# A change to a kernel

A Trainium2 kernel in raw Bass. Each change is traced through the code before it is run; then its result is given, and at the end why.

## The inputs

From the reference program:

~~~python
kernel_name = 'mk_perceiver_d1_seqx_r2_a2e981'
~~~

The reference program's inputs, by name, type and shape:

~~~text
x: float32 [2, 128, 2048]
ctx_4096: float32 [2, 2048, 2048]
L0_xattn_x1_scale: float32 [1]
L0_xattn_x1_zp: float32 [1]
L0_xattn_x2_scale: float32 [1]
L0_xattn_x2_zp: float32 [1]
L0_attn_attn_qkvw: float32 [2048, 6144]
L0_attn_attn_qkvb: float32 [6144]
L0_attn_attn_ow: float32 [2048, 2048]
L0_attn_attn_ob: float32 [2048]
L0_ffn_W_base: float32 [2048, 2048]
L0_ffn_b_base: float32 [2048]
L0_ffn_W_router: float32 [8, 2048]
L0_ffn_A: float32 [8, 16, 2048]
L0_ffn_B: float32 [8, 2048, 16]
~~~

## The kernel

This version passes the check below. Parts that the changes do not touch are left out, as marked.

~~~python
import concourse.bass as bass
from concourse import mybir
from contextlib import ExitStack
B, T, D = 2, 128, 2048
P = 128
HEADS, HD = 32, 64
EXPERTS, RANK = 8, 16
LORA_SCALING = 32.0 / RANK
EPS = 1e-5
KT = D // P
COLS = 512
CH = D // COLS
PIECES = 4
KP = KT // PIECES
PIECE = KP * COLS
GROUPS = 4
TILES = 4
AW = EXPERTS * RANK + EXPERTS
SCALE = HD ** -0.5
ROUND = 1.5 * 2.0 ** 23
QMAX, QMID = 255.0, 128.0
CTX_PIECES = B * CH * PIECES
OW0, BASE0, LORA = 12, 16, 17
WEIGHT_CHUNKS = 21
def perceiver_layer(nc, x_in, ctx_pieces, quant_in, qkv_pieces, qk_bias_in, v_bias_in, ow_pieces, ob_in,
                    base_pieces, base_bias_in, aw_pieces, expert_b_in, out):
    fp32, f32r, bf16, u32 = mybir.dt.float32, mybir.dt.float32r, mybir.dt.bfloat16, mybir.dt.uint32
    ALU = mybir.AluOpType
    ACT = mybir.ActivationFunctionType
    AX = mybir.AxisListType
    ctx = ExitStack()
    with ctx:
        def sb(name, shape, dt=fp32):
            return ctx.enter_context(nc.sbuf_tensor(name, shape, dt))
        def sem(name):
            return ctx.enter_context(nc.semaphore(name))
        x = sb("x", [P, B, D])
        xT_hi = sb("xT_hi", [P, KT, B * T], f32r)
        xT_lo = sb("xT_lo", [P, KT, B * T], f32r)
        attT_hi = sb("attT_hi", [P, KT, B * T], f32r)
        attT_lo = sb("attT_lo", [P, KT, B * T], f32r)
        raw = sb("raw", [P, PIECES, PIECE])
        w_hi = sb("w_hi", [P, PIECES, PIECE], f32r)
        w_lo = sb("w_lo", [P, PIECES, PIECE], f32r)
        group = sb("group", [P, 3, 1024])
        qT = group[:, 0, :].rearrange("p (t n) -> p t n", t=TILES)
        kT = group[:, 1, :].rearrange("p (t n) -> p t n", t=TILES)
        v = group[:, 2, :].rearrange("p (b n) -> p b n", b=B)
        xn = group[:, 0:2, :].rearrange("p a n -> p (a n)")
        xq = group[:, 2, :].bitcast(bf16)
        soft = sb("soft", [P, 4, COLS])
        probs = soft[:, 0:2, :]
        probsT = soft[:, 2:4, :]
        xqT = soft[:, :, :].rearrange("p a n -> p (a n)").bitcast(bf16).rearrange(
            "p (b k t) -> p b k t", b=B, k=KT)
        h_part = soft[:, 0, :]
        h = soft[:, 1, :]
        hwT = soft[:, 2, 0:B * T].rearrange("p (b t) -> p b t", b=B)
        rows = sb("rows", [P, 2, D])
        ctx_q = rows[:, :, :].rearrange("p a n -> p (a n)").bitcast(bf16).rearrange(
            "p (s n) -> p s n", s=PIECES)
        expert_b = rows[:, 1, :]
        col_term = sb("col_term", [P, COLS])
        ident = sb("ident", [P, P])
        ident_bf = sb("ident_bf", [P, P], bf16)
        ones_bf = sb("ones_bf", [P, P], bf16)
        qk_bias = sb("qk_bias", [P, 2 * KT])
        quant = sb("quant", [P, 4])
        inv_s1, inv_s2, off1, off2, s12, col_scale, off12 = (sb(n, [P, 1]) for n in (
            "inv_s1", "inv_s2", "off1", "off2", "s12", "col_scale", "off12"))
        row_term = sb("row_term", [P, B])
        row_sum = sb("row_sum", [P, B])
        stats = sb("stats", [P, B, CH, 6])
        mean_var = sb("mean_var", [P, B, 2])
        var_eps, root, inv_root, better, rstd, xq_scale, xq_bias = (sb(n, [P, B]) for n in (
            "var_eps", "root", "inv_root", "better", "rstd", "xq_scale", "xq_bias"))
        row_max, neg_max, exp_sum, inv_sum = (sb(n, [P, 4, TILES]) for n in (
            "row_max", "neg_max", "exp_sum", "inv_sum"))
        expert_ids = sb("expert_ids", [P, EXPERTS])
        top_prob, route_exp, route_prob, one_hot, combine = (sb(n, [P, B, EXPERTS]) for n in (
            "top_prob", "route_exp", "route_prob", "one_hot", "combine"))
        top_id = sb("top_id", [P, B, EXPERTS], u32)
        top_idf = sb("top_idf", [P, B, EXPERTS])
        route_max, route_sum, route_inv, top2_sum, top2_inv = (sb(n, [P, B]) for n in (
            "route_max", "route_sum", "route_inv", "top2_sum", "top2_inv"))
        top2_weight = sb("top2_weight", [P, B, 2])
        ps = ctx.enter_context(nc.psum_tensor("ps", [P, 8, COLS], fp32))
        SET_A, SET_B = 0, 2
        SCORES, PROBST, ATT = 4, 6, 7
        x_in_done = [sem(f"x_in_done{b}") for b in range(B)]
        quant_in_done = sem("quant_in_done")
        qk_bias_done = sem("qk_bias_done")
        ctx_in = [sem(f"ctx_in{j}") for j in range(PIECES)]
        weights_in = [sem(f"weights_in{j}") for j in range(PIECES)]
        row_in = [sem(f"row_in{i}") for i in range(2)]
        constants = sem("constants")
        ident_zero = sem("ident_zero")
        setup = sem("setup")
        quant_ready = sem("quant_ready")
        root_arg, root_done = sem("root_arg"), sem("root_done")
        xq_affine = sem("xq_affine")
        xq_scaled = sem("xq_scaled")
        xq_ready = sem("xq_ready")
        xq_summed = sem("xq_summed")
        xq_turned = sem("xq_turned")
        xqT_ready = sem("xqT_ready")
        ctx_scaled = sem("ctx_scaled")
        ctx_rounded = sem("ctx_rounded")
        ctx_quantised = sem("ctx_quantised")
        ctx_used = sem("ctx_used")
        col_ready = sem("col_ready")
        x1_sum = sem("x1_sum")
        x1_ready = sem("x1_ready")
        x1_stats = sem("x1_stats")
        normalised = sem("normalised")
        xn_turned = sem("xn_turned")
        xT_hi_ready = sem("xT_hi_ready")
        xT_ready = sem("xT_ready")
        w_hi_ready = sem("w_hi_ready")
        w_ready = sem("w_ready")
        w_used = sem("w_used")
        m0_done = sem("m0_done")
        qk_stored = sem("qk_stored")
        v_stored = sem("v_stored")
        scored = sem("scored")
        max_ready, neg_max_ready = sem("max_ready"), sem("neg_max_ready")
        exp_ready = sem("exp_ready")
        inv_sum_ready = sem("inv_sum_ready")
        probs_ready = sem("probs_ready")
        probs_turned = sem("probs_turned")
        probsT_ready = sem("probsT_ready")
        att_done = sem("att_done")
        att_hi_ready = sem("att_hi_ready")
        att_ready = sem("att_ready")
        bias_added = sem("bias_added")
        x2_ready = sem("x2_ready")
        x2_stats = sem("x2_stats")
        h_part_ready = sem("h_part_ready")
        h_ready = sem("h_ready")
        route_exps = sem("route_exps")
        route_arg = sem("route_arg")
        route = sem("route")
        hw_ready = sem("hw_ready")
        hw_turned = sem("hw_turned")
        hwT_ready = sem("hwT_ready")
        out_summed = sem("out_summed")
        out_ready = sem("out_ready")
        stored = sem("stored")
        block = ctx.enter_context(nc.Block())
        def columns(n):
            return bass.ds(n * COLS, COLS)
        @block.sync
        def _(sp):
            sp.dma_start(quant[:, :], quant_in.partition_broadcast(P)).then_inc(quant_in_done, 16)
            sp.dma_start(x[:, 0, :], x_in[0, :, :]).then_inc(x_in_done[0], 16)
            def ctx_piece(c, j, first=False):
                if not first:
                    sp.wait_ge(ctx_quantised, (c - 1) * PIECES + j + 1)
                sp.dma_start(raw[:, j, :], ctx_pieces[c, j, :, :]).then_inc(ctx_in[j], 16)
            for j in range(PIECES):
                ctx_piece(0, j, first=True)
            sp.dma_start(x[:, 1, :], x_in[1, :, :]).then_inc(x_in_done[1], 16)
            sp.dma_start(qk_bias[:, :], qk_bias_in).then_inc(qk_bias_done, 16)
            with sp.Fori(1, B * CH) as c:
                for j in range(PIECES):
                    ctx_piece(c, j)
            def weight_piece(source, c, w, j):
                sp.wait_ge(w_ready, (w - 1) * PIECES + j + 1)
                width = source.shape[-1]
                sp.dma_start(raw[:, j, 0:width], source[c, j, :, :]).then_inc(weights_in[j], 16)
            for j in range(PIECES):
                sp.wait_ge(ctx_quantised, CTX_PIECES - PIECES + j + 1)
                sp.dma_start(raw[:, j, :], qkv_pieces[0, j, :, :]).then_inc(weights_in[j], 16)
            with sp.Fori(1, OW0) as c:
                for j in range(PIECES):
                    weight_piece(qkv_pieces, c, c, j)
            with sp.Fori(0, CH) as c:
                for j in range(PIECES):
                    weight_piece(ow_pieces, c, c + OW0, j)
            for j in range(PIECES):
                weight_piece(base_pieces, 0, BASE0, j)
            for j in range(PIECES):
                weight_piece(aw_pieces, 0, LORA, j)
            with sp.Fori(1, CH) as c:
                for j in range(PIECES):
                    weight_piece(base_pieces, c, c + LORA, j)
            for c in range(CH):
                for b in range(B):
                    sp.wait_ge(out_ready, 2 * c + b + 1)
                    sp.dma_start(out[b, :, c * COLS:(c + 1) * COLS], x[:, b, c * COLS:(c + 1) * COLS])\
                      .then_inc(stored, 16)
            sp.wait_ge(stored, 16 * CH * B)
        @block.gpsimd
        def _(pool):
            pool.memset(ident_bf[:, :], 0.0).then_inc(ident_zero, 1)
            pool.memset(ident[:, :], 0.0).then_inc(ident_zero, 1)
            pool.memset(ones_bf[:, :], 1.0).then_inc(constants, 1)
            for e in range(EXPERTS):
                ins = pool.memset(expert_ids[:, e:e + 1], float(e))
            ins.then_inc(constants, 1)
            pool.wait_ge(ident_zero, 2)
            for m in (ident_bf, ident):
                pool.affine_select(out=m[:, :], in_=m[:, :], compare_op=ALU.not_equal, fill=1.0, base=0,
                                   pattern=[[-1, P]], channel_multiplier=1).then_inc(constants, 1)
            pool.wait_ge(ctx_used, CTX_PIECES)
            pool.dma_start(rows[:, 0, :], v_bias_in.partition_broadcast(P)).then_inc(row_in[0], 16)
            pool.dma_start(rows[:, 1, :], ob_in.partition_broadcast(P)).then_inc(row_in[1], 16)
            pool.wait_ge(row_in[1], 16)
            for b in range(B):
                pool.wait_ge(normalised, b + 1)
                pool.tensor_tensor(x[:, b, :], x[:, b, :], rows[:, 1, :], ALU.add).then_inc(bias_added, 1)
            pool.wait_ge(bias_added, B)
            pool.dma_start(expert_b, expert_b_in).then_inc(row_in[1], 16)
            pool.wait_ge(v_stored, GROUPS)
            pool.dma_start(rows[:, 0, :], base_bias_in.partition_broadcast(P)).then_inc(row_in[0], 16)
            pool.wait_ge(row_in[0], 32)
            for b in range(B):
                pool.wait_ge(normalised, B + b + 1)
                pool.tensor_tensor(x[:, b, :], x[:, b, :], rows[:, 0, :], ALU.add).then_inc(bias_added, 1)
        @block.scalar
        def _(act):
            def ln_root(k, b):
                act.wait_ge(root_arg, k)
                act.activation(root[:, b:b + 1], var_eps[:, b:b + 1], ACT.Sqrt).then_inc(root_done, 1)
            def xq_scale_shift(b):
                act.wait_ge(xq_affine, b + 1)
                if b:
                    act.wait_ge(xq_summed, b)
                act.activation(xn, x[:, b, :], ACT.Identity, scale=xq_scale[:, b:b + 1],
                               bias=xq_bias[:, b:b + 1]).then_inc(xq_scaled, 1)
            def xq_sums(b):
                act.wait_ge(xq_ready, b + 1)
                act.activation(xn, xq, ACT.Copy, accum_out=row_sum[:, b:b + 1]).then_inc(xq_summed, 1)
            def xq_copies(b):
                for i in range(2):
                    act.wait_ge(xq_turned, 2 * b + i + 1)
                    act.activation(xqT[:, b, 8 * i:8 * i + 8, :].rearrange("p k t -> p (k t)"),
                                   ps[:, 4 + 2 * b + i, :].bitcast(bf16), ACT.Copy).then_inc(xqT_ready, 1)
            def ctx_scale(c, j):
                act.wait_ge(ctx_in[j], 16 * (c + 1))
                act.activation(raw[:, j, :], raw[:, j, :], ACT.Identity, scale=inv_s2[:, 0:1],
                               bias=quant[:, 3:4]).then_inc(ctx_scaled, 1)
            def ctx_columns(b, n):
                c = b * CH + n
                act.wait_ge(ctx_used, PIECES * (c + 1))
                if not (b == 0 and isinstance(n, int) and n == 0):
                    act.wait_ge(x1_sum, c)
                act.activation(col_term[:, :], ps[:, bass.ds(2 * n + 1, 1), :].rearrange("p a n -> p (a n)"),
                               ACT.Identity, scale=col_scale[:, 0:1],
                               bias=row_term[:, b:b + 1]).then_inc(col_ready, 1)
            def xT_round(k, b):
                for i in range(4):
                    act.wait_ge(xn_turned, k + i + 1)
                    act.activation(xT_hi[:, 4 * i:4 * i + 4, b * T:(b + 1) * T],
                                   ps[:, 4 + i, :].rearrange("p (k t) -> p k t", k=4), ACT.Copy)\
                       .then_inc(xT_hi_ready, 1)
            def ctx_chunk(b, n):
                ctx_scale(b * CH + n, 0)
                ctx_scale(b * CH + n, 1)
                ctx_columns(b, n - 1)
                ctx_scale(b * CH + n, 2)
                ctx_scale(b * CH + n, 3)
            ln_root(1, 0)
            xq_scale_shift(0)
            ctx_scale(0, 0)
            xq_copies(0)
            for j in range(1, PIECES):
                ctx_scale(0, j)
            xq_sums(0)
            ln_root(2, 1)
            ctx_scale(1, 0)
            ctx_scale(1, 1)
            xq_scale_shift(1)
            act.wait_ge(quant_ready, 2)
            ctx_columns(0, 0)
            ctx_scale(1, 2)
            ctx_scale(1, 3)
            xq_sums(1)
            xq_copies(1)
            with act.Fori(2, CH) as n:
                ctx_chunk(0, n)
            act.wait_ge(quant_ready, 3)
            ctx_scale(CH, 0)
            ctx_scale(CH, 1)
            ctx_columns(0, CH - 1)
            ctx_scale(CH, 2)
            ctx_scale(CH, 3)
            ln_root(3, 0)
            ctx_chunk(1, 1)
            xT_round(0, 0)
            with act.Fori(2, CH) as n:
                ctx_chunk(1, n)
            def split(w, j, used=None, width=PIECE):
                act.wait_ge(weights_in[j], 16 * (w + 1))
                if used is not None:
                    act.wait_ge(w_used, used)
                if width == PIECE:
                    dst, src = w_hi[:, j, :], raw[:, j, :]
                else:
                    dst = w_hi[:, j, 0:2 * width].rearrange("p (k c) -> p k c", k=KP)[:, :, 0:AW]
                    src = raw[:, j, 0:width].rearrange("p (k c) -> p k c", k=KP)
                act.activation(dst, src, ACT.Copy).then_inc(w_hi_ready, 1)
            def split_next(w, j):
                split(w + 1, j, PIECES * w + j + 1)
            def store_qk(which, g, w, guard=None):
                act.wait_ge(w_used, PIECES * (w + 1))
                if guard is not None:
                    act.wait_ge(*guard)
                dst, first = (qT, SET_A) if which == 0 else (kT, SET_B)
                for t in range(TILES):
                    ins = act.activation(dst[:, t, :], ps[:, first + t // 2, 256 * (t % 2):256 * (t % 2) + 256],
                                         ACT.Identity, bias=qk_bias[:, bass.ds(which * KT + g * TILES + t, 1)])
                ins.then_inc(qk_stored, 1)
            def exps(g, q):
                act.wait_ge(neg_max_ready, 4 * g + q + 1)
                if q >= 2:
                    act.wait_ge(probs_turned, 4 * g + q - 1)
                for t in range(TILES):
                    ins = act.activation(probs[:, q % 2, t * T:(t + 1) * T],
                                         ps[:, SCORES + q % 2, t * T:(t + 1) * T], ACT.Exp, scale=SCALE,
                                         bias=neg_max[:, q, t:t + 1], accum_out=exp_sum[:, q, t:t + 1])
                ins.then_inc(exp_ready, 1)
            def copy_probsT(g, q):
                act.wait_ge(probs_turned, 4 * g + q + 1)
                if q >= 2:
                    act.wait_ge(att_done, 2 * g + 1)
                act.activation(probsT[:, q % 2, :], ps[:, PROBST, :], ACT.Copy).then_inc(probsT_ready, 1)
            def att_round(g, b):
                act.wait_ge(att_done, 2 * g + b + 1)
                act.activation(attT_hi[:, bass.ds(g * TILES, TILES), b * T:(b + 1) * T],
                               ps[:, ATT, :].rearrange("p (t n) -> p t n", t=TILES), ACT.Copy)\
                   .then_inc(att_hi_ready, 1)
            split(0, 0)
            ctx_columns(1, CH - 1)
            split(0, 1)
            ln_root(4, 1)
            split(0, 2)
            split(0, 3)
            xT_round(4, 1)
            act.wait_ge(qk_bias_done, 16)
            for j in range(PIECES):
                split_next(0, j)
            for j in range(PIECES - 1):
                split_next(1, j)
            store_qk(0, 0, 1, (xn_turned, 8))
            split_next(1, 3)
            for j in range(PIECES - 1):
                split_next(2, j)
            store_qk(1, 0, 2)
            split_next(2, 3)
            def attention_1(g, w):
                exps(g, 0)
                exps(g, 1)
                split_next(w, 0)
                copy_probsT(g, 0)
                exps(g, 2)
                split_next(w, 1)
                copy_probsT(g, 1)
                exps(g, 3)
                split_next(w, 2)
                att_round(g, 0)
                copy_probsT(g, 2)
            with act.Fori(1, GROUPS) as g:
                wq = 3 * g
                attention_1(g - 1, wq)
                store_qk(0, g, wq, (scored, 4 * g))
                split_next(wq, 3)
                copy_probsT(g - 1, 3)
                split_next(wq + 1, 0)
                att_round(g - 1, 1)
                split_next(wq + 1, 1)
                split_next(wq + 1, 2)
                store_qk(1, g, wq + 1)
                split_next(wq + 1, 3)
                for j in range(PIECES):
                    split_next(wq + 2, j)
            attention_1(GROUPS - 1, OW0)
            copy_probsT(GROUPS - 1, 3)
            att_round(GROUPS - 1, 1)
            split(OW0 + 1, 3, PIECES * OW0 + 6)
            for w in (OW0 + 1, OW0 + 2):
                for j in range(PIECES):
                    split_next(w, j)
            ln_root(5, 0)
# ... lines 385 to 408 left out
        def _(dve):
            steps = [0]
            def step(ins):
                steps[0] += 1
                ins.then_inc(setup, 1)
                dve.wait_ge(setup, steps[0])
            def ln_start(k, b):
                step(dve.bn_aggr(mean_var[:, b, :], stats[:, b, :, :].rearrange("p c s -> p (c s)")))
                dve.tensor_scalar(var_eps[:, b:b + 1], mean_var[:, b, 1:2], EPS, None, ALU.add)\
                   .then_inc(root_arg, 1)
            def ln_finish(k, b):
                dve.wait_ge(root_done, k)
                s = slice(b, b + 1)
                step(dve.reciprocal(inv_root[:, s], root[:, s]))
                step(dve.tensor_scalar(better[:, s], var_eps[:, s], inv_root[:, s], root[:, s], ALU.mult, ALU.add))
                step(dve.tensor_scalar(better[:, s], better[:, s], 0.5, None, ALU.mult))
                step(dve.reciprocal(rstd[:, s], better[:, s]))
            def normalise(b):
                dve.tensor_scalar(xn, x[:, b, :], mean_var[:, b, 0:1], rstd[:, b:b + 1], ALU.subtract, ALU.mult)\
                   .then_inc(normalised, 1)
            def quant_terms():
                dve.wait_ge(quant_in_done, 16)
                dve.reciprocal(inv_s1[:, :], quant[:, 0:1])
                dve.tensor_scalar(off1[:, :], quant[:, 1:2], -1.0, QMID, ALU.mult, ALU.add)
                dve.tensor_scalar(off2[:, :], quant[:, 3:4], -1.0, QMID, ALU.mult, ALU.add)
                step(dve.tensor_tensor(s12[:, :], quant[:, 0:1], quant[:, 2:3], ALU.mult))
                step(dve.tensor_tensor(off12[:, :], s12[:, :], off2[:, :], ALU.mult))
                dve.tensor_tensor(col_scale[:, :], s12[:, :], off1[:, :], ALU.mult)
                dve.reciprocal(inv_s2[:, :], quant[:, 2:3]).then_inc(quant_ready, 1)
            def to_integers(dst, a):
                return dve.tensor_scalar(dst, a, ROUND, ROUND + QMID, ALU.add, ALU.subtract)
            def cut(a):
                return dve.tensor_scalar(a, a, -QMID, QMAX - QMID, ALU.max, ALU.min)
            def ln1_start(b):
                dve.wait_ge(x_in_done[b], 16)
                for n in range(CH):
                    ins = dve.bn_stats(stats[:, b, n, :], x[:, b, n * COLS:(n + 1) * COLS])
                step(ins)
                ln_start(b + 1, b)
            def ln1_affine(b):
                ln_finish(b + 1, b)
                s = slice(b, b + 1)
                step(dve.tensor_scalar(xq_scale[:, s], rstd[:, s], inv_s1[:, 0:1], None, ALU.mult))
                step(dve.tensor_scalar(xq_bias[:, s], xq_scale[:, s], mean_var[:, b, 0:1], -1.0, ALU.mult, ALU.mult))
                dve.tensor_scalar(xq_bias[:, s], xq_bias[:, s], quant[:, 1:2], None, ALU.add).then_inc(xq_affine, 1)
            def ln1_quantise(b):
                dve.wait_ge(xq_scaled, b + 1)
                if b:
                    dve.wait_ge(xq_turned, 2)
                step(to_integers(xq, xn))
                cut(xq).then_inc(xq_ready, 1)
            quant_terms()
            ln1_start(0)
            ln1_affine(0)
            ln1_quantise(0)
            def ctx_round(c, j, first):
                dve.wait_ge(ctx_scaled, PIECES * c + j + 1)
                if not first:
                    dve.wait_ge(ctx_used, PIECES * (c - 1) + j + 1)
                to_integers(ctx_q[:, j, :], raw[:, j, :]).then_inc(ctx_rounded, 1)
            def ctx_cut(c, j):
                dve.wait_ge(ctx_rounded, PIECES * c + j + 1)
                cut(ctx_q[:, j, :]).then_inc(ctx_quantised, 1)
            def ctx_pair(c, j, first=False):
                ctx_round(c, j, first)
                ctx_round(c, j + 1, first)
                ctx_cut(c, j)
                ctx_cut(c, j + 1)
            def x1_update(b, n):
                c = b * CH + n
                dve.wait_ge(col_ready, c + 1)
                dve.scalar_tensor_tensor(out=col_term[:, :],
                                         in0=ps[:, bass.ds(2 * n, 1), :].rearrange("p a n -> p (a n)"),
                                         scalar=s12[:, 0:1], in1=col_term[:, :], op0=ALU.mult, op1=ALU.add)\
                   .then_inc(x1_sum, 1)
                dve.wait_ge(x1_sum, c + 1)
                dve.tensor_tensor(x[:, b, columns(n)], x[:, b, columns(n)], col_term[:, :], ALU.add)\
                   .then_inc(x1_ready, 1)
                dve.wait_ge(x1_ready, c + 1)
                dve.bn_stats(stats[:, b, bass.ds(n, 1), :].rearrange("p a s -> p (a s)"), x[:, b, columns(n)])\
                   .then_inc(x1_stats, 1)
            def row_terms(b):
                dve.wait_ge(xq_summed, b + 1)
                step(dve.tensor_scalar(row_term[:, b:b + 1], off1[:, :], float(D), row_sum[:, b:b + 1],
                                       ALU.mult, ALU.add))
                dve.tensor_scalar(row_term[:, b:b + 1], row_term[:, b:b + 1], off12[:, 0:1], None,
                                  ALU.mult).then_inc(quant_ready, 1)
            def ctx_chunk(b, n):
                ctx_pair(b * CH + n, 0)
                x1_update(b, n - 1)
                ctx_pair(b * CH + n, 2)
            ctx_pair(0, 0, first=True)
            ctx_pair(0, 2, first=True)
            row_terms(0)
            ln1_start(1)
            ctx_pair(1, 0)
            ln1_affine(1)
            x1_update(0, 0)
            ctx_pair(1, 2)
            ln1_quantise(1)
            row_terms(1)
            with dve.Fori(2, CH) as n:
                ctx_chunk(0, n)
            ctx_pair(CH, 0)
            x1_update(0, CH - 1)
            dve.wait_ge(x1_stats, CH)
            ln_start(3, 0)
            ctx_pair(CH, 2)
            ln_finish(3, 0)
            dve.wait_ge(xq_turned, 2 * B)
            normalise(0)
            def xT_rest(k, b):
                for i in range(4):
                    dve.wait_ge(xT_hi_ready, k + i + 1)
                    part = xT_hi[:, 4 * i:4 * i + 4, b * T:(b + 1) * T].bitcast(fp32)
                    dve.tensor_tensor(xT_lo[:, 4 * i:4 * i + 4, b * T:(b + 1) * T],
                                      ps[:, 4 + i, :].rearrange("p (k t) -> p k t", k=4), part,
                                      ALU.subtract).then_inc(xT_ready, 1)
            ctx_chunk(1, 1)
            xT_rest(0, 0)
            with dve.Fori(2, CH) as n:
                ctx_chunk(1, n)
            def split(w, j, width=PIECE):
                dve.wait_ge(w_hi_ready, PIECES * w + j + 1)
                if width == PIECE:
                    dst, src, hi = w_lo[:, j, :], raw[:, j, :], w_hi[:, j, :].bitcast(fp32)
                else:
                    both = w_hi[:, j, 0:2 * width].rearrange("p (k c) -> p k c", k=KP)
                    dst, hi = both[:, :, AW:2 * AW], both[:, :, 0:AW].bitcast(fp32)
                    src = raw[:, j, 0:width].rearrange("p (k c) -> p k c", k=KP)
                dve.tensor_tensor(dst, src, hi, ALU.subtract).then_inc(w_ready, 1)
            split(0, 0)
            x1_update(1, CH - 1)
            dve.wait_ge(x1_stats, 2 * CH)
            ln_start(4, 1)
            split(0, 1)
            ln_finish(4, 1)
            dve.wait_ge(xn_turned, 4)
            normalise(1)
            split(0, 2)
            split(0, 3)
            xT_rest(4, 1)
            def store_v(g, w, bank):
                dve.wait_ge(w_used, PIECES * (w + 1))
                for b in range(B):
                    ins = dve.tensor_tensor(v[:, b, :], ps[:, bank + b, :], rows[:, 0, columns(g)], ALU.add)
                ins.then_inc(v_stored, 1)
            dve.wait_ge(row_in[0], 16)
            for j in range(PIECES - 1):
                split(1, j)
            store_v(0, 0, SET_B)
            split(1, 3)
            for j in range(PIECES):
                split(2, j)
            for j in range(PIECES):
                split(3, j)
            def maxima(g, q):
                dve.wait_ge(scored, 4 * g + q + 1)
                dve.tensor_reduce(row_max[:, q, :], ps[:, SCORES + q % 2, :].rearrange("p (t n) -> p t n", t=TILES),
                                  AX.X, ALU.max).then_inc(max_ready, 1)
                dve.wait_ge(max_ready, 4 * g + q + 1)
                dve.tensor_scalar(neg_max[:, q, :], row_max[:, q, :], -SCALE, None, ALU.mult)\
                   .then_inc(neg_max_ready, 1)
            def divide_by_sums(g, q):
                dve.wait_ge(exp_ready, 4 * g + q + 1)
                dve.reciprocal(inv_sum[:, q, :], exp_sum[:, q, :]).then_inc(inv_sum_ready, 1)
                dve.wait_ge(inv_sum_ready, 4 * g + q + 1)
                for t in range(TILES):
                    part = probs[:, q % 2, t * T:(t + 1) * T]
                    ins = dve.tensor_scalar(part, part, inv_sum[:, q, t:t + 1], None, ALU.mult)
                ins.then_inc(probs_ready, 1)
            def att_rest(g, b):
                dve.wait_ge(att_hi_ready, 2 * g + b + 1)
                dve.tensor_tensor(attT_lo[:, bass.ds(g * TILES, TILES), b * T:(b + 1) * T],
                                  ps[:, ATT, :].rearrange("p (t n) -> p t n", t=TILES),
                                  attT_hi[:, bass.ds(g * TILES, TILES), b * T:(b + 1) * T].bitcast(fp32),
                                  ALU.subtract).then_inc(att_ready, 1)
            def attention_1(g, w):
# ... lines 587 to 597 left out
                att_rest(g, 0)
            with dve.Fori(1, GROUPS) as g:
                wq = 3 * g
                attention_1(g - 1, wq)
# ... lines 602 to 611 left out
            def x2_update(w, c, b, bank, used=None):
                dve.wait_ge(w_used, PIECES * (w + 1) if used is None else used)
                xc = x[:, b, c * COLS:(c + 1) * COLS]
                dve.tensor_tensor(xc, xc, ps[:, bank, :], ALU.add).then_inc(x2_ready, 1)
                updates[0] += 1
                dve.wait_ge(x2_ready, updates[0])
                dve.bn_stats(stats[:, b, c, :], xc).then_inc(x2_stats, 1)
# ... lines 619 to 666 left out
            for b in range(B):
# ... lines 668 to 683 left out
                for e in range(EXPERTS):
                    part = h[:, b * AW + e * RANK:b * AW + (e + 1) * RANK]
                    ins = dve.tensor_scalar(part, part, combine[:, b, e:e + 1], None, ALU.mult)
                ins.then_inc(hw_ready, 1)
            for j in range(PIECES - 1):
# ... lines 689 to 692 left out
            def out_update(c, bank):
                dve.wait_ge(out_summed, c + 1)
                for b in range(B):
                    xc = x[:, b, c * COLS:(c + 1) * COLS]
                    dve.tensor_tensor(xc, xc, ps[:, bank + b, :], ALU.add).then_inc(out_ready, 1)
# ... lines 698 to 705 left out
        def _(pe):
            def ctx_chunk(b, n):
                c = b * CH + n
                for j in range(PIECES):
                    pe.wait_ge(ctx_quantised, PIECES * c + j + 1)
                    for k in range(KP):
                        kt = j * KP + k
                        moving = ctx_q[:, j, k * COLS:(k + 1) * COLS]
                        for lhsT, bank in ((xqT[:, b, kt, :], 2 * n), (ones_bf[:, :], 2 * n + 1)):
                            ins = pe.matmul(ps[:, bass.ds(bank, 1), :].rearrange("p a n -> p (a n)"), lhsT, moving,
                                            start=kt == 0, stop=kt == KT - 1)
                    ins.then_inc(ctx_used, 1)
            def turn_xn(k, b):
                pe.wait_ge(normalised, k // 4 + 1)
                for i in range(4):
                    if k:
                        pe.wait_ge(xT_ready, k - 4 + i + 1)
                    for t in range(4):
                        kt = 4 * i + t
                        ins = pe.transpose(ps[:, 4 + i, t * P:(t + 1) * P], xn[:, kt * P:(kt + 1) * P], ident[:, :])
                    ins.then_inc(xn_turned, 1)
            def turn_xq(b):
                pe.wait_ge(xq_ready, b + 1)
                for i in range(2):
                    for t in range(8):
                        kt = 8 * i + t
                        ins = pe.transpose(ps[:, 4 + 2 * b + i, :].bitcast(bf16)[:, t * P:(t + 1) * P],
                                           xq[:, kt * P:(kt + 1) * P], ident_bf[:, :])
                    ins.then_inc(xq_turned, 1)
            pe.wait_ge(constants, 4)
            turn_xq(0)
            pe.wait_ge(xqT_ready, 2)
            with pe.Fori(0, 2) as n:
                ctx_chunk(0, n)
            turn_xq(1)
            pe.wait_ge(xqT_ready, 4)
            with pe.Fori(2, CH) as n:
                ctx_chunk(0, n)
            pe.wait_ge(x1_ready, 1)
# ... lines 745 to 749 left out
            pe.wait_ge(xT_ready, 4)
            with pe.Fori(2, CH) as n:
                ctx_chunk(1, n)
            def tokens_piece(lhs_hi, lhs_lo, j, first_bank, batches, closes=True):
                for b in batches:
                    tok = slice(b * T, (b + 1) * T)
                    for k in range(KP):
                        kt = j * KP + k
                        cols = slice(k * COLS, (k + 1) * COLS)
                        for n, (a, w) in enumerate(((lhs_hi, w_hi), (lhs_hi, w_lo), (lhs_lo, w_hi))):
                            ins = pe.matmul(ps[:, first_bank + b, :], a[:, kt, tok], w[:, j, cols],
                                            start=kt == 0 and n == 0,
                                            stop=closes and kt == KT - 1 and n == 2)
                return ins
            def piece_ready(w, j):
                pe.wait_ge(w_ready, PIECES * w + j + 1)
            def tokens_chunk(lhs_hi, lhs_lo, w, bank):
                for j in range(PIECES):
                    piece_ready(w, j)
                    tokens_piece(lhs_hi, lhs_lo, j, bank, range(B)).then_inc(w_used, 1)
            def features_piece(w, j, bank):
                piece_ready(w, j)
                for k in range(KP):
                    kt = j * KP + k
                    for t in range(TILES):
                        cols = slice(k * COLS + t * P, k * COLS + (t + 1) * P)
                        for n, (wp, a) in enumerate(((w_hi, xT_hi), (w_lo, xT_hi), (w_hi, xT_lo))):
                            ins = pe.matmul(ps[:, bank + t // 2, 256 * (t % 2):256 * (t % 2) + 256],
                                            wp[:, j, cols], a[:, kt, :], start=kt == 0 and n == 0 and t % 2 == 0,
                                            stop=kt == KT - 1 and n == 2, skip_group_check=True)
                ins.then_inc(w_used, 1)
            pe.wait_ge(x1_ready, CH + 2)
# ... lines 782 to 794 left out
            def scores(g, q):
                if q >= 2:
                    pe.wait_ge(exp_ready, 4 * g + q - 1)
                r, tok = slice(HD * (q % 2), HD * (q % 2) + HD), slice((q // 2) * T, (q // 2 + 1) * T)
                for t in range(TILES):
                    ins = pe.matmul(ps[:, SCORES + q % 2, t * T:(t + 1) * T], qT[r, t, tok], kT[r, t, tok],
                                    start=True, stop=True)
                ins.then_inc(scored, 1)
            def turn_probs(g, q):
                pe.wait_ge(probs_ready, 4 * g + q + 1)
                if q:
                    pe.wait_ge(probsT_ready, 4 * g + q)
                for t in range(TILES):
                    ins = pe.transpose(ps[:, PROBST, t * T:(t + 1) * T], probs[:, q % 2, t * T:(t + 1) * T],
                                       ident[:, :])
                ins.then_inc(probs_turned, 1)
            def attend(g, b):
                pe.wait_ge(probsT_ready, 4 * g + 2 * b + 2)
                pe.wait_ge(v_stored, g + 1)
                if b:
                    pe.wait_ge(att_ready, 2 * g + b)
                for t in range(TILES):
                    for odd in range(2):
                        head = 2 * t + odd
                        ins = pe.matmul(ps[HD * odd:HD * (odd + 1), ATT, t * T:(t + 1) * T],
                                        v[:, b, head * HD:(head + 1) * HD], probsT[:, odd, t * T:(t + 1) * T],
                                        start=True, stop=True)
                ins.then_inc(att_done, 1)
            with pe.Fori(1, GROUPS) as g:
                wq = 3 * g
                last = g - 1
# ... lines 826 to 846 left out
            def ow_piece(w, j, bank, batches=range(B)):
                piece_ready(w, j)
                return tokens_piece(attT_hi, attT_lo, j, bank, batches)
            last = GROUPS - 1
            pe.wait_ge(qk_stored, 2 * GROUPS)
# ... lines 852 to 885 left out
            for j in range(PIECES):
                piece_ready(BASE0, j)
                tokens_piece(xT_hi, xT_lo, j, SET_B, (0,), closes=False)
                if j == 2:
                    turn_xn(12, 1)
            pe.wait_ge(xT_ready, 16)
            for j in range(PIECES):
                tokens_piece(xT_hi, xT_lo, j, SET_B, (1,), closes=False).then_inc(w_used, 1)
            for j in range(PIECES):
                piece_ready(LORA, j)
# ... lines 896 to 903 left out
            def base_chunk(c, bank):
                for j in range(PIECES):
                    piece_ready(LORA + c, j)
                    tokens_piece(xT_hi, xT_lo, j, bank, range(B), closes=False).then_inc(w_used, 1)
            def add_lora(c, bank):
                for b in range(B):
                    ins = pe.matmul(ps[:, bank + b, :], hwT[:, b, :], expert_b[:, c * COLS:(c + 1) * COLS],
                                    start=False, stop=True)
                ins.then_inc(out_summed, 1)
            pe.wait_ge(x2_ready, 8)
# ... lines 914 to 928 left out
def _in_pieces(w, chunks):
    n = w.shape[1] // chunks
    return w.reshape(PIECES, KP, P, chunks, n).transpose(3, 0, 2, 1, 4).reshape(chunks, PIECES, P, KP * n)
def kernel(x, ctx_4096, L0_xattn_x1_scale, L0_xattn_x1_zp, L0_xattn_x2_scale, L0_xattn_x2_zp, L0_attn_attn_qkvw,
           L0_attn_attn_qkvb, L0_attn_attn_ow, L0_attn_attn_ob, L0_ffn_W_base, L0_ffn_b_base, L0_ffn_W_router,
           L0_ffn_A, L0_ffn_B):
    import numpy as np
    import concourse.bacc as bacc
    from concourse.bass_utils import run_bass_kernel_spmd
    x, ctx_4096, qkvw, qkvb, ow, ob, w_base, b_base, w_router, a, b = (np.asarray(t) for t in (
# ... lines 939 to 942 left out
    arrays = {
        "x_in": x,
        "ctx_pieces": np.concatenate([_in_pieces(c, CH) for c in ctx_4096]),
        "quant_in": np.concatenate([np.asarray(t).reshape(1) for t in (
            L0_xattn_x1_scale, L0_xattn_x1_zp, L0_xattn_x2_scale, L0_xattn_x2_zp)]),
# ... lines 948 to 957 left out
    arrays = {name: np.ascontiguousarray(t) for name, t in arrays.items()}
    nc = bacc.Bacc("TRN2", target_bir_lowering=False, num_devices=1, dynamic_dma_scratch_size=4096)
    args = [nc.dram_tensor(n, t.shape, mybir.dt.from_np(t.dtype), kind="ExternalInput").ap()
            for n, t in arrays.items()]
    out = nc.dram_tensor("out", (B, T, D), mybir.dt.float32, kind="ExternalOutput").ap()
    perceiver_layer(nc, *args, out)
    r = run_bass_kernel_spmd(nc, [arrays], core_ids=[0])
    return r.results[0]["out"]
~~~

## The check

Each version is built for the chip and then run in the instruction-level simulator with its race detector on. The run must end, and the outputs must be finite and agree with the reference within bounds. A version can fail by a data race, a semaphore race, a deadlock, NaN or inf, wrong values, a read of memory that it has not written, or a refusal by the build. The simulator fills memory that was never written with NaN and refuses most reads of bytes that still belong to an earlier tile. The race detector takes semaphore waits and drains, with what follows from them, as order. Queue order serves between TensorE's matmuls and transposes, except in the row-tile case below; on another engine it does not order a compute instruction's write after an earlier compute instruction's read, whatever the distance. It also counts as data races, when nothing orders them, two engines on one PSUM bank and 32-partition quadrant, reads included; two matmuls from different row tiles of one tiling mode into one bank and quadrant; and two Pool instructions in which different Q7 cores both read or both write the same 16 partitions, the cores being counted from each operand's start partition. A wait on an engine's compute instruction covers its earlier compute instructions. Most reads of SBUF or PSUM bytes last written under another tensor's name are refused, padding included.

## Change 1, to the kernel above

~~~diff
--- before.py
+++ after.py
@@ -20,6 +20,7 @@
 ROUND = 1.5 * 2.0 ** 23
 QMAX, QMID = 255.0, 128.0
 CTX_PIECES = B * CH * PIECES
+CTX_SLOTS = 2 * PIECES
 OW0, BASE0, LORA = 12, 16, 17
 WEIGHT_CHUNKS = 21
 def perceiver_layer(nc, x_in, ctx_pieces, quant_in, qkv_pieces, qk_bias_in, v_bias_in, ow_pieces, ob_in,
@@ -40,6 +41,8 @@
         attT_hi = sb("attT_hi", [P, KT, B * T], f32r)
         attT_lo = sb("attT_lo", [P, KT, B * T], f32r)
         raw = sb("raw", [P, PIECES, PIECE])
+        with nc.sbuf_tensor("ctx_raw", [P, CTX_SLOTS, PIECE], fp32) as ctx_raw:
+            pass
         w_hi = sb("w_hi", [P, PIECES, PIECE], f32r)
         w_lo = sb("w_lo", [P, PIECES, PIECE], f32r)
         group = sb("group", [P, 3, 1024])
@@ -147,21 +150,27 @@
         out_ready = sem("out_ready")
         stored = sem("stored")
         block = ctx.enter_context(nc.Block())
+        def ctx_slot(c, j):
+            if isinstance(c, int):
+                return ctx_raw[:, c % 2 * PIECES + j, :]
+            return ctx_raw[:, bass.ds(c % 2 * PIECES + j, 1), :].rearrange("p a n -> p (a n)")
         def columns(n):
             return bass.ds(n * COLS, COLS)
         @block.sync
         def _(sp):
             sp.dma_start(quant[:, :], quant_in.partition_broadcast(P)).then_inc(quant_in_done, 16)
             sp.dma_start(x[:, 0, :], x_in[0, :, :]).then_inc(x_in_done[0], 16)
-            def ctx_piece(c, j, first=False):
-                if not first:
-                    sp.wait_ge(ctx_quantised, (c - 1) * PIECES + j + 1)
-                sp.dma_start(raw[:, j, :], ctx_pieces[c, j, :, :]).then_inc(ctx_in[j], 16)
-            for j in range(PIECES):
-                ctx_piece(0, j, first=True)
+            def ctx_piece(c, j):
+                if not isinstance(c, int):
+                    sp.wait_ge(ctx_rounded, (c - 2) * PIECES + j + 1)
+                sp.dma_start(ctx_slot(c, j), ctx_pieces[c, j, :, :]).then_inc(ctx_in[j], 16)
+            for j in range(PIECES):
+                ctx_piece(0, j)
             sp.dma_start(x[:, 1, :], x_in[1, :, :]).then_inc(x_in_done[1], 16)
+            for j in range(PIECES):
+                ctx_piece(1, j)
             sp.dma_start(qk_bias[:, :], qk_bias_in).then_inc(qk_bias_done, 16)
-            with sp.Fori(1, B * CH) as c:
+            with sp.Fori(2, B * CH) as c:
                 for j in range(PIECES):
                     ctx_piece(c, j)
             def weight_piece(source, c, w, j):
@@ -169,7 +178,6 @@
                 width = source.shape[-1]
                 sp.dma_start(raw[:, j, 0:width], source[c, j, :, :]).then_inc(weights_in[j], 16)
             for j in range(PIECES):
-                sp.wait_ge(ctx_quantised, CTX_PIECES - PIECES + j + 1)
                 sp.dma_start(raw[:, j, :], qkv_pieces[0, j, :, :]).then_inc(weights_in[j], 16)
             with sp.Fori(1, OW0) as c:
                 for j in range(PIECES):
@@ -238,7 +246,7 @@
                                    ps[:, 4 + 2 * b + i, :].bitcast(bf16), ACT.Copy).then_inc(xqT_ready, 1)
             def ctx_scale(c, j):
                 act.wait_ge(ctx_in[j], 16 * (c + 1))
-                act.activation(raw[:, j, :], raw[:, j, :], ACT.Identity, scale=inv_s2[:, 0:1],
+                act.activation(ctx_slot(c, j), ctx_slot(c, j), ACT.Identity, scale=inv_s2[:, 0:1],
                                bias=quant[:, 3:4]).then_inc(ctx_scaled, 1)
             def ctx_columns(b, n):
                 c = b * CH + n
@@ -330,6 +338,7 @@
                 act.activation(attT_hi[:, bass.ds(g * TILES, TILES), b * T:(b + 1) * T],
                                ps[:, ATT, :].rearrange("p (t n) -> p t n", t=TILES), ACT.Copy)\
                    .then_inc(att_hi_ready, 1)
+            act.wait_ge(ctx_rounded, CTX_PIECES - PIECES)
             split(0, 0)
             ctx_columns(1, CH - 1)
             split(0, 1)
@@ -465,7 +474,7 @@
                 dve.wait_ge(ctx_scaled, PIECES * c + j + 1)
                 if not first:
                     dve.wait_ge(ctx_used, PIECES * (c - 1) + j + 1)
-                to_integers(ctx_q[:, j, :], raw[:, j, :]).then_inc(ctx_rounded, 1)
+                to_integers(ctx_q[:, j, :], ctx_slot(c, j)).then_inc(ctx_rounded, 1)
             def ctx_cut(c, j):
                 dve.wait_ge(ctx_rounded, PIECES * c + j + 1)
                 cut(ctx_q[:, j, :]).then_inc(ctx_quantised, 1)
~~~

### Trace

1. Hunks, in order.
- `CTX_SLOTS = 2 * PIECES`, a constant of 8.
- `ctx_raw`, [P, 8, 2048] fp32, is opened in a `with` whose body is `pass`, between `raw` and `w_hi`.
- `ctx_slot(c, j)` names slot `c % 2 * PIECES + j`, with a static form and a `bass.ds` form.
- SP: `ctx_piece` goes to `ctx_slot`. It has no wait when `c` is a Python int, and otherwise waits on `ctx_rounded` at `(c - 2) * PIECES + j + 1`. Chunk 1 is issued before the loop, which now starts at 2.
- SP: the wait on `ctx_quantised` before the first weight DMAs is removed.
- ACT: `ctx_scale` works in place on `ctx_slot`.
- ACT: `act.wait_ge(ctx_rounded, CTX_PIECES - PIECES)` is added before `split(0, 0)`.
- DVE: `ctx_round` reads `ctx_slot`.

2. Where does `ctx_raw` lie? PIECE = 4 * 512 = 2048 floats = 8 KiB, so the tensor takes 64 KiB per partition. Its space is given back at once. The next two tensors, `w_hi` and `w_lo`, are 32 KiB each. With a stack-like allocator they take exactly those bytes: slots 0..3 are `w_hi[:, 0..3]` and slots 4..7 are `w_lo[:, 0..3]`. Peak space does not grow. Even chunks use the bytes of `w_hi`, odd chunks those of `w_lo`. Nothing else is allocated in that range.

3. Does `w_hi` overwrite a context chunk too early? The last even chunk is c = 6. ACT writes `w_hi[:, 0, :]` in `split(0, 0)`, and DVE reads chunk 6 in `ctx_round(6, j)`. The added wait is for 32 - 4 = 28. Each round adds 1 in order of (c, j), so 28 covers rounds (0,0) to (6,3). The scale of chunk 6 lies before those rounds through `ctx_scaled`, and its DMA lies before `split(0, 0)` through ACT's wait on `ctx_in[j]` at 128, for chunk 7. All four `w_hi` slots are free when the wait passes.

4. Does `w_lo` overwrite chunk 7 too early? DVE `split(0, 0)` writes `w_lo[:, 0, :]`, which is slot 4, read by `ctx_round(7, 0)` on the same engine. Queue order does not serve there. `ctx_pair(7, 2)` ends with `ctx_cut(7, 3)`, whose line is `dve.wait_ge(ctx_rounded, PIECES * c + j + 1)`, that is 32. It stands before the split, and every round has completed by then.

5. Could the added ACT wait deadlock? Reaching 28 needs `ctx_scaled` up to 28, already issued by ACT in the loop `Fori(2, CH)` that ends with chunk 7. DVE's rounds of chunk 6 also need `ctx_used` up to chunk 5 and `x1_update` of chunks 4 and 5, whose column terms ACT supplies in `ctx_chunk(1, 1)` and `ctx_chunk(1, 2)`. None of it depends on `split(0, 0)` or the later `ctx_columns(1, CH - 1)`. The wait can be met.

6. Was the removed `ctx_quantised` wait needed for `raw`? `raw` is now touched by weights only. Its first access is the DMA of `qkv_pieces[0, j]`, so there is no earlier reader. Each `weights_in[j]` has one DMA in flight: the DMA of chunk 1 waits `w_ready` at j + 1, after DVE's split, which follows ACT's wait on `weights_in[j]` at 16. This group is ordered.

7. Names: `ctx_slot` reads are of bytes written by DMA and scale under `ctx_raw`. `w_hi` and `w_lo` are fully written over 2048 elements by `split(0, j)` before PE reads them after `w_ready`. The LORA split with its narrower width rewrites and reads within `w_hi`. No read under a stale name appears.

8. Slot reuse by SP: chunk 2, j = 0 goes into slot 0 and waits `ctx_rounded` >= 1, the round (0,0) that read the slot. Chunk 4 waits 9 for round (2,0), and chunk 7, j = 3 waits 5 * 4 + 4 = 24 for round (5,3). The data in each slot is free in time.

9. Now the semaphore of those DMAs. The line is `sp.dma_start(ctx_slot(c, j), ctx_pieces[c, j, :, :]).then_inc(ctx_in[j], 16)`, with the one semaphore `ctx_in[j]` for both parities. In the kernel before, chunk 1 waited `ctx_quantised` >= j + 1, which follows ACT's wait on `ctx_in[j]` at 16, so one DMA per semaphore was in flight. What separates chunk 0 and chunk 1 now? SP issues `ctx_piece(0, 0..3)`, then `x[:, 1, :]`, then `ctx_piece(1, 0..3)`, with no wait anywhere among them.

10. ACT's first context wait is `act.wait_ge(ctx_in[j], 16 * (c + 1))`, with c = 0, j = 0: `ctx_in[0]` >= 16. DMA (0,0) adds 16 and DMA (1,0) adds 16, and both can be in flight. The Trainium skill's DMA page says that each transfer is spread over up to 16 engines that post +1 each, that completion is not FIFO per issuing queue, and that two DMAs in flight on one semaphore can let a wait for 16·(k+1) pass before DMA k has fully landed. It advises one semaphore per in-flight slot. So the wait for 16 can be met by increments of (1,0) while slot 0 is still incomplete.

11. Does anything else order them? `root_arg` and `xq_affine` concern x and `quant` only; they do not touch `ctx_in`. SP's `x[:, 1, :]` transfer in between adds to `x_in_done[1]`, and SP does not wait on it. Queue order on SP is not completion order. No line closes it.

12. A middle trip shows the same pattern. For c = 2, j = 0, SP waits round (0,0), which implies `ctx_in[0]` had reached 16, but DMA (1,0) may still be open. ACT's wait for 32, c = 1, can then be met partly by chunk 2. The same holds up to chunk 7, whose DMA may overlap chunk 6.

13. Build side: the register form `c % 2 * PIECES + j` uses a remainder of a loop value. Whether the builder lowers it cannot be told from the printed lines; it is ordinary index arithmetic by a power of two. The operand shapes are [P, 2048] fp32 in both forms, legal for DMA, ACT and DVE.

14. Weighing: memory placement, slot reuse and the hand-over to the weights are all ordered. The one fault is that `ctx_in[j]` is shared by two outstanding DMAs, present from the first context wait on every schedule as an unordered pair of increments. The forecast is a semaphore race at ACT's wait on `ctx_in[0]`. A data race on slot 0 would be the same fault seen from the memory side.

Verdict before the run: it fails with a semaphore race (chance of passing: 8 in 100).

### Result

The version failed with a semaphore race.

~~~text
SemaphoreRace: Activation (I-351) waits for semaphore $104 ctx_in0 >= 16, which can be met by SP (I-54) (incremented it to 16) and also by SP (I-59) (incremented it to 32): on hardware the wait may pass after either.
~~~

## Trying a fix

Steps 9 and 10 found this fault: I-54 and I-59 are, likely, the DMAs of chunks 0 and 1 for j = 0, both on `ctx_in0`, and I-351 is the `ctx_scale(0, 0)` wait for 16. Each slot needs its own semaphore, which keeps two chunks in flight.

~~~diff
--- before.py
+++ after.py
@@ -94,5 +94,5 @@
         quant_in_done = sem("quant_in_done")
         qk_bias_done = sem("qk_bias_done")
-        ctx_in = [sem(f"ctx_in{j}") for j in range(PIECES)]
+        ctx_in = [sem(f"ctx_in{j}") for j in range(CTX_SLOTS)]
         weights_in = [sem(f"weights_in{j}") for j in range(PIECES)]
         row_in = [sem(f"row_in{i}") for i in range(2)]
@@ -162,7 +162,8 @@
             sp.dma_start(x[:, 0, :], x_in[0, :, :]).then_inc(x_in_done[0], 16)
             def ctx_piece(c, j):
-                if not isinstance(c, int):
+                if c >= 2:
                     sp.wait_ge(ctx_rounded, (c - 2) * PIECES + j + 1)
-                sp.dma_start(ctx_slot(c, j), ctx_pieces[c, j, :, :]).then_inc(ctx_in[j], 16)
+                sp.dma_start(ctx_slot(c, j), ctx_pieces[c, j, :, :])\
+                  .then_inc(ctx_in[c % 2 * PIECES + j], 16)
             for j in range(PIECES):
                 ctx_piece(0, j)
@@ -171,5 +172,5 @@
                 ctx_piece(1, j)
             sp.dma_start(qk_bias[:, :], qk_bias_in).then_inc(qk_bias_done, 16)
-            with sp.Fori(2, B * CH) as c:
+            for c in range(2, B * CH):
                 for j in range(PIECES):
                     ctx_piece(c, j)
@@ -246,5 +247,5 @@
                                    ps[:, 4 + 2 * b + i, :].bitcast(bf16), ACT.Copy).then_inc(xqT_ready, 1)
             def ctx_scale(c, j):
-                act.wait_ge(ctx_in[j], 16 * (c + 1))
+                act.wait_ge(ctx_in[c % 2 * PIECES + j], 16 * (c // 2 + 1))
                 act.activation(ctx_slot(c, j), ctx_slot(c, j), ACT.Identity, scale=inv_s2[:, 0:1],
                                bias=quant[:, 3:4]).then_inc(ctx_scaled, 1)
@@ -286,5 +287,5 @@
             xq_sums(1)
             xq_copies(1)
-            with act.Fori(2, CH) as n:
+            for n in range(2, CH):
                 ctx_chunk(0, n)
             act.wait_ge(quant_ready, 3)
@@ -297,5 +298,5 @@
             ctx_chunk(1, 1)
             xT_round(0, 0)
-            with act.Fori(2, CH) as n:
+            for n in range(2, CH):
                 ctx_chunk(1, n)
             def split(w, j, used=None, width=PIECE):
~~~

Each of the eight semaphores counts chunks of one parity, to 16, 32, 48 and 64. The next DMA on it waits for `ctx_rounded` of chunk c - 2, which follows ACT's wait on the same semaphore. Python loops on SP and ACT make the index static. Four more semaphores are needed, which should fit. The remaining risk is a hidden fault in the bytes shared with `w_hi` and `w_lo`; the waits for 28 and 32 appear to cover it. Chance of passing: 86 in 100.

The patched version passed the check.

The pass confirms that eight semaphores, one for each slot of `ctx_raw`, end the reported race; the patched version was not run on a chip. The patch cures the fault, adds no wait and keeps two chunks in flight. It gives up the register loops over context chunks on SP and ACT, which are now Python loops; DVE keeps the register form of `ctx_slot`. The forecast's fear of a hidden fault in the shared bytes did not come true. The printed lines show no other place to mend.

## Why change 1 failed

The deciding rule comes from the Trainium skill's DMA page: a DMA's 16 increments come from engines that finish independently, so with two DMAs in flight on one semaphore a wait for 16 can pass on a mix of their increments, before either has fully landed. Before the change `sp.wait_ge(ctx_quantised, (c - 1) * PIECES + j + 1)` held the next DMA on `ctx_in[j]` back until after ACT's wait for the one before; the change issues chunk 1 with no such wait.

A chip could be harmed (not run): ACT could scale stale bytes, or late data could overwrite scaled ones.

The trace in hindsight. The forecast of the trace was right. Steps 9 and 10 decided it.

Step 2 guessed the allocator's placement; no message shows it, and the pass is only consistent with it. Step 13's doubt about the remainder of a loop value is settled: the failing version was built and reached the simulator, and the patched version still uses that form on DVE. No run showed a second fault.

To carry over. When a DMA stream gets a second buffer and its wait is relaxed, check every wait that counts only some of the DMAs on its semaphore. Each increment that it does not count must be ordered after the wait, or after the increments that it counts; one semaphore for each slot, reused only after the wait on it, gives that order. Several DMAs may share a semaphore when the only wait counts them all, as `sp.wait_ge(stored, 16 * CH * B)` does.
